# A change to a kernel

A Trainium2 kernel in raw Bass. Each change is traced through the code before it is run; then its result is given, and at the end why.

## The inputs

From the reference program:

~~~python
kernel_name = 'mk_decoder_postln_d2_seqx_r4_061b62'
~~~

The reference program's inputs, by name, type and shape:

~~~text
x: float32 [8, 256, 256]
ctx_1024: float32 [8, 256, 256]
L0_attn_norm1_w: float32 [256]
L0_attn_norm1_b: float32 [256]
L0_attn_wq: float32 [256, 256]
L0_attn_bq: float32 [256]
L0_attn_wk: float32 [256, 256]
L0_attn_bk: float32 [256]
L0_attn_wv: float32 [256, 256]
L0_attn_bv: float32 [256]
L0_attn_wg: float32 [256, 256]
L0_attn_bg: float32 [256]
L0_attn_wo: float32 [256, 256]
L0_attn_bo: float32 [256]
L0_attn_gn_w: float32 [256]
L0_attn_gn_b: float32 [256]
L0_attn_norm2_w: float32 [256]
L0_attn_norm2_b: float32 [256]
L0_attn_w_in: float32 [256, 1364]
L0_attn_b_in: float32 [1364]
L0_attn_w_out: float32 [682, 256]
L0_attn_b_out: float32 [256]
L0_xattn_w_q: float32 [256, 256]
L0_xattn_b_q: float32 [256]
L0_xattn_w_k: float32 [256, 256]
L0_xattn_b_k: float32 [256]
L0_xattn_w_v: float32 [256, 256]
L0_xattn_b_v: float32 [256]
L0_xattn_w_o: float32 [256, 256]
L0_xattn_b_o: float32 [256]
L0_ffn_W_r: float32 [256, 256]
L0_ffn_W_k: float32 [256, 256]
L0_ffn_W_v: float32 [256, 256]
L0_ffn_mu_r: float32 [256]
L0_ffn_mu_k: float32 [256]
L1_attn_W_qkv: float32 [256, 768]
L1_attn_b_qkv: float32 [768]
L1_attn_W_out: float32 [256, 256]
L1_attn_b_out: float32 [256]
L1_attn_rel_emb_k: float32 [129, 16]
L1_attn_rel_emb_v: float32 [129, 16]
L1_xattn_igate_w: float32 [4, 768]
L1_xattn_igate_b: float32 [4]
L1_xattn_fgate_w: float32 [4, 768]
L1_xattn_fgate_b: float32 [4]
L1_xattn_out_w: float32 [256]
L1_ffn_w_q: float32 [256, 2048]
L1_ffn_bn_gamma: float32 [2048]
L1_ffn_bn_beta: float32 [2048]
L1_ffn_keys: float32 [8, 64, 2, 128]
L1_ffn_down_embed: float32 [4096, 256]
L1_ffn_up_embed: float32 [4096, 256]
~~~

## The kernel

This version passes the check below. Parts that the changes do not touch are left out, as marked.

~~~python
import math
from contextlib import ExitStack
import concourse.bass as bass
from concourse import mybir
import numpy as np
P = 128
BATCHES = 8
SEQ = 256
D = 256
DC = D // P
TT = SEQ // P
HEADS = 16
# ... lines 13 to 63 left out
def turn(pe, dst, src, ident):
    for t in range(TT):
        for c in range(DC):
            last = pe.transpose(dst[:, c, t * P:t * P + P], src[:, t, c * P:c * P + P], ident[:])
    return last
def project(pe, dst, wt, src):
    for c in range(DC):
        last = pe.matmul(dst, wt[:, c], src[:, c, :], start=c == 0, stop=c == DC - 1)
    return last
def by_token(pe, dst, src, wt):
    for t in range(TT):
        for c in range(DC):
            last = pe.matmul(dst[:, t, :], src[:, c, t * P:t * P + P], wt[:, c, :],
# ... lines 77 to 93 left out
def retention_layer(nc, mem, bank, ident, room, ident_in, x_in, x_out, w, nb):
# ... lines 95 to 101 left out
    XS = 4
# ... lines 103 to 587 left out
def cross_attention_layer(nc, mem, bank, ident, room, before, x_out, w, nb):
# ... lines 589 to 594 left out
    XS = 5
# ... lines 596 to 604 left out
    xin, cT, xT = sb("xin", [XS, TT, D]), sb("cT", [2, DC, SEQ]), room(12288, 2, DC, SEQ)
# ... lines 606 to 707 left out
    def scalar(act):
# ... lines 709 to 717 left out
        for s in STEPS:
# ... lines 719 to 724 left out
            if (b := x_turn_of(s)) is not None:
# ... lines 726 to 728 left out
                nc.scalar.activation(xT[:, b % 2], tiles(work), ACT.Copy).then_inc(xT_ready, 1)
# ... lines 730 to 805 left out
    def tensor(pe):
# ... lines 807 to 886 left out
        def project_q(b, m):
# ... lines 888 to 890 left out
            for g in range(DC):
                last = project(pe, tiles(work)[:, g], wq[:, :, g * P:g * P + P], xT[:, b % 2])
# ... lines 893 to 953 left out
def channel_mix_layer(nc, mem, bank, ident, before, x_out, w, nb):
    XS = 4
# ... lines 956 to 1122 left out
def relative_attention_layer(nc, mem, bank, ident, room, yout, ident_in, x_in, x_out, w, nb):
# ... lines 1124 to 1144 left out
    XS = 6
    xin, xT = sb("xin", [XS, TT, D]), sb("xT", [2, DC, SEQ])
# ... lines 1147 to 1276 left out
    def scalar(act, beside):
# ... lines 1278 to 1294 left out
        for s in STEPS:
            if (b := x_turn_of(s - 1)) is not None:
# ... lines 1297 to 1299 left out
                nc.scalar.activation(xT[:, b % 2], tiles(bank[0]), ACT.Copy).then_inc(xT_ready, 1)
# ... lines 1301 to 1439 left out
    def tensor(pe, beside):
# ... lines 1441 to 1546 left out
        for s in STEPS:
# ... lines 1548 to 1574 left out
            if (b := project_of(s)) is not None:
# ... lines 1576 to 1579 left out
                for k, wt, done in ((0, wq, q_mm), (1, wk, k_mm)):
                    for g in range(DC):
                        last = project(pe, tiles(bank[k])[:, g], wt[:, :, g * P:g * P + P], xT[:, b % 2])
# ... lines 1583 to 1585 left out
                by_token(pe, tiles(bank[2]), xT[:, b % 2], wv).then_inc(v_mm, 1)
# ... lines 1587 to 1618 left out
def mlstm_layer(nc, front, bank, ident, room, before, later, x_out, w, nb):
# ... lines 1620 to 1643 left out
    xT = room(8192, nb, DC, SEQ)
# ... lines 1645 to 1701 left out
    def d_bank(U, k):
        return bank[HP * (U % 2) + k]
# ... lines 1704 to 1810 left out
    def scalar(act, beside):
        yield
        def keep_x(b):
            act.wait_ge(turned, b + 1)
            nc.scalar.activation(xT[:, b], tiles(turn_bank(b)), ACT.Copy).then_inc(xT_act, 1)
# ... lines 1816 to 1841 left out
        for s in STEPS:
            if (U := unit(s + 1)) is not None:
# ... lines 1844 to 1847 left out
                for k in range(HP):
                    row = NH * b + HP * pair + k
                    for t, cut in enumerate((slice(0, 256), slice(256, SPAN))):
                        last = nc.scalar.activation(decay[:, U % 2, k, cut], d_bank(U, k)[:, cut], ACT.Exp,
# ... lines 1852 to 1866 left out
    def vector(dve, beside):
        dve.wait_ge(gates_loaded, 16 * len(gate_loads))
        def keep_x(b):
            dve.wait_ge(turned, b + 1)
            dve.tensor_copy(xT[:, b], tiles(turn_bank(b))).then_inc(xT_dve, 1)
# ... lines 1872 to 1959 left out
    def tensor(pe, beside):
# ... lines 1961 to 1965 left out
                else:
                    pe.wait_ge(x_loaded[0], 16 * (nb - 3))
                x = xin[:, b]
            else:
                x = before["result"](pe, b)
            if b < 2:
                before["probs_taken"](pe, b)
            else:
                pe.wait_ge((xT_act, xT_dve)[b % 2], b // 2)
            turn(pe, tiles(turn_bank(b)), x, ident).then_inc(turned, 1)
        def add_lines(wide, b, src, first, last):
            at = GW * (b % 4)
            for k in range(DC):
                done = pe.matmul(bank[6][at:at + GW, SEQ:2 * SEQ], wide[:, k, b // 4], src[:, k],
                                 start=first and k == 0, stop=last and k == DC - 1)
            return done
        def lines_of_context(b):
            if b == 0:
                pe.wait_ge(consts, 1)
                before["dist_taken"](pe)
                pe.wait_ge(c_loaded, 16 * nb)
            add_lines(w_c, b, cT[:, b], b < 4, False)
        def lines_of_x(b):
            pe.wait_ge((xT_act, xT_dve)[b % 2], b // 2 + 1)
            done = add_lines(w_x, b, xT[:, b], False, b >= 4)
            if b == nb - 1:
                done.then_inc(lines_mm, 1)
        for k in range(FRONT):
            for b in ((0, 1), (2,), (3,), (4, 5), (), (), ())[k]:
                turn_x(b)
            for b in ((), (), (), (0, 1, 2), (3, 4, 5), (6, 7), ())[k]:
                lines_of_context(b)
            if k == 5:
                turn_x(nb - 2)
            for b in ((), (), (), (), (), (0, 1, 2, 3, 4, 5), (6,))[k]:
                lines_of_x(b)
            yield
        turn_x(nb - 1)
        lines_of_x(nb - 1)
        pe.wait_ge(gates_loaded, 16 * len(gate_loads))
        pe.wait_ge(lines_ready, 1)
        pe.matmul(bank[6][:, 0:SEQ], select[:], lines[:], start=True, stop=True).then_inc(gates_mm, 1)
        def products(U):
            b, pair = U // HP, U % HP
            if U >= 1:
                pe.wait_ge(c_ready, U)
            for t in range(TT):
                for k in range(HP):
                    at = slice(k * DH, k * DH + DH)
                    last = pe.matmul(qk_bank(k)[:, 256 * t:256 * t + 256 - P * t],
                                     cT[at, b, pair, t * P:t * P + P], xT[at, b, pair, t * P:SEQ],
                                     start=True, stop=True)
            last.then_inc(qk_mm, 1)
        def distances(U):
            b, pair = U // HP, U % HP
            if U >= 2:
                pe.wait_ge(decay_ready, U - 1)
            for k in range(HP):
                pe.matmul(d_bank(U, k)[:, 0:SPAN], minus[:, NH * b + HP * pair + k], m_parts[:],
                          start=True, stop=False)
                behind = d_bank(U, k)[:].rearrange("p (t s) -> p t s", t=TT)[:, :, 0:P]
                last = pe.matmul(behind, ident16[:], mask16[:], start=False, stop=True)
            last.then_inc(d_mm, 1)
        def outputs(U):
            b, pair = U // HP, U % HP
            pe.wait_ge(c_ready, U + 1)
            if U == 0:
                pe.wait_ge(v_loaded, 16 * TT * nb)
                pe.wait_ge(v_ones, 1)
                pe.wait_ge(percol_ready, 1)
            if b >= 1:
                pe.wait_ge(hn_part, b)
            for k in range(HP):
                h = HP * pair + k
                pe.matmul(h_bank(0)[:, h], c[:, U % 2, k, 0:P], v[:, b, 0, h], start=True, stop=True)
                pe.matmul(h_bank(1)[:, h], c[:, U % 2, k, P:256], v[:, b, 0, h], start=True, stop=False)
                last = pe.matmul(h_bank(1)[:, h], c[:, U % 2, k, 256:SPAN], v[:, b, 1, h], start=False, stop=True)
            last.then_inc(h_mm, 1)
        def columns(kind, row):
            for t in range(TT):
                at = (kind * TT + t) * R
                last = pe.transpose(bank[6][:, at:at + R], row[0:R, t * P:t * P + P], ident[0:R, 0:R])
            last.then_inc(percol_mm, 1)
        def keep_going(n):
            for _ in range(n):
                pe.matmul(d_bank(1, 0)[:], ident[:], xT[:, 0].rearrange("p c s -> p (c s)"), start=True, stop=True)
        products(0)
        keep_going(4)
        pe.wait_ge(a_ready, 1)
        columns(0, a)
        keep_going(2)
        pe.wait_ge(exact_ready, 1)
        pe.wait_ge(m_ready, 1)
        for s in STEPS:
            if (U := unit(s)) is not None and U >= 1:
                products(U)
            if (U := unit(s + 1)) is not None:
                if U == 9:
                    later["centre_taken"](pe)
                distances(U)
# ... lines 2066 to 2071 stand in the diff
    def give_x(sp, b, to, done):
        sp.wait_ge(stored[b % 2], 16 * (b // 2 + 1))
        sp.dma_start(to, batch_of(x_out, b)).then_inc(done, 16)
    def result(engine, b):
        engine.wait_ge(y_ready, b + 1)
        return yout[:, b % 2]
    def finished(engine):
        for k in range(2):
            engine.wait_ge(stored[k], 16 * (nb // 2))
    def decays_made(engine, units=UNITS):
        engine.wait_ge(decay_ready, units)
    def outputs_read(engine):
        engine.wait_ge(hn_part, nb)
    yield dict(sync=sync, gpsimd=gpsimd, scalar=scalar, vector=vector, tensor=tensor), dict(
        give_x=give_x, result=result, finished=finished, decays_made=decays_made, outputs_read=outputs_read)
def later_layers(nc, mem, bank, ident_in, x_in, x_mids, x_out, w_first, w_second, w_third, nb):
    ident = mem.enter_context(nc.sbuf_tensor("later_ident", [P, P], F32))
    FRONT_STEP = GROUPS * nb
    openings = dict(sync=(FRONT_STEP - 14, *range(FRONT_STEP - 11, FRONT_STEP - 11 + nb), FRONT_STEP - 2,
                          FRONT_STEP - 1), gpsimd=range(FRONT_STEP - 13, FRONT_STEP - 12 + nb),
                    scalar=(FRONT_STEP - 1,), vector=(FRONT_STEP - 1,), tensor=(FRONT_STEP - 1,))
    of_rel, of_mls, of_peer = {}, {}, {}
    with ExitStack() as middle:
        shared = middle.enter_context(nc.sbuf_tensor("later_shared", [P, 13312], F32))
        yout = middle.enter_context(nc.sbuf_tensor("rel_yout", [P, 2, TT, D], F32))
        def room(at, *shape):
            return shaped(shared[:, at:at + math.prod(shape)], shape)
        parts = mlstm_layer(nc, middle, bank, ident, room, of_rel, of_peer, x_mids[1], w_second, nb)
        next(parts)
        with ExitStack() as early:
            first, waits = relative_attention_layer(nc, early, bank, ident, room, yout, ident_in, x_in, x_mids[0],
                                                    w_first, nb)
        of_rel.update(waits)
        second, waits = next(parts)
        of_mls.update(waits)
        parts = peer_layer(nc, mem, bank, ident, of_mls, x_mids[1], x_out, w_third, nb)
        next(parts)
    third, waits = next(parts)
    of_peer.update(waits)
    def chained(name, engine):
        last = third[name](engine)
        def beside_mls(s):
            next(last)
        steps = second[name](engine, beside_mls)
        def beside(s):
            if s in openings[name] or s >= FRONT_STEP:
                next(steps)
        first[name](engine, beside)
        for _ in steps:
            pass
        for _ in last:
            pass
    with nc.Block() as block:
        @block.sync
        def _(sp):
            chained("sync", sp)
        @block.gpsimd
        def _(pool):
            chained("gpsimd", pool)
        @block.scalar
        def _(act):
            chained("scalar", act)
        @block.vector
        def _(dve):
            chained("vector", dve)
        @block.tensor
        def _(pe):
            chained("tensor", pe)
def peer_layer(nc, mem, bank, ident, before, x_in, x_out, w, nb):
    PH, NK, TOP = 8, 64, 8
    BLOCKS = 2 * PH
    COLS = 32
    TOKENS = nb * SEQ
    CH = 32
    PICKS = PH * TOP
    XW = D + 1
    XS = 3
    SLOTS = 16
    TILES = TT * nb
    LEAD = 12
# ... lines 2152 to 2170 left out
    xT, xcT = sb("xT", [2, DC, SEQ]), sb("xcT", [DC, SEQ])
# ... lines 2172 to 2298 left out
    def scalar(act):
        def keep_turned(m):
# ... lines 2301 to 2307 left out
            nc.scalar.activation(xT[:, m % 2], tiles(bank[2]), ACT.Copy).then_inc(xT_ready, 1)
# ... lines 2309 to 2504 left out
    def tensor(pe):
# ... lines 2506 to 2573 left out
        def go_down(d):
# ... lines 2575 to 2583 left out
            for e in range(2):
                last = project(pe, tiles(bank[3 + k % 2])[:, e], down[:, :, 2 * k + e, :], xT[:, m % 2])
# ... lines 2586 to 2680 left out
    both = np.stack([padded(w_in[:, :HID], HC * P), padded(w_in[:, HID:], HC * P)], 1)
# ... lines 2682 to 2774 left out
    ident = mem.enter_context(nc.sbuf_tensor("first_ident", [P, P], F32))
# ... lines 2776 to 2820 left out
        bank = [banks.enter_context(nc.psum_tensor(f"bank{k}", [P, 512], F32)) for k in range(8)]
# ... lines 2822 to 2851 left out
~~~

## The check

Each version is built for the chip and then run in the instruction-level simulator with its race detector on. The run must end, and the outputs must be finite and agree with the reference within bounds. A version can fail by a data race, a semaphore race, a deadlock, NaN or inf, wrong values, a read of memory that it has not written, or a refusal by the build. The simulator fills memory that was never written with NaN and refuses most reads of bytes that still belong to an earlier tile.

## Change 1, to the kernel above

~~~diff
--- before.py
+++ after.py
@@ -2066,6 +2066,7 @@
             if s == 0:
                 pe.wait_ge(floor_ready, 1)
                 columns(1, floor_row)
+                keep_going(4)
             if (U := unit(s - 1)) is not None:
                 outputs(U)
             beside(s)
~~~

### Trace

1. The diff has one hunk. In `tensor` of `mlstm_layer`, inside `if s == 0:`, it adds `keep_going(4)` after `columns(1, floor_row)`. That issues four matmuls with output `d_bank(1, 0)[:]`, stationary `ident[:]` and moving `xT[:, 0]` rearranged to 512 columns. The added calls contain no wait and no increment.

2. Which bank is it? `d_bank(U, k)` returns `bank[HP * (U % 2) + k]`. Units are split as `b, pair = U // HP, U % HP`, and `pair` indexes the DC = 2 chunks of `cT`, so HP = 2. This gives `d_bank(0, 0)` = bank 0, `d_bank(0, 1)` = bank 1, `d_bank(1, 0)` = bank 2 and `d_bank(1, 1)` = bank 3. Each bank is [128, 512] fp32, so every added matmul fills all 2 KiB per partition of bank 2.

3. Are the operands legal? `ident` is [128, 128] and `xT[:, 0]` is [128, 2, 256], which becomes 512 columns in one bank. The two earlier calls use the same shapes. `xT[:, 0]` was written by `keep_x(0)`, and `lines_of_x(0)` waits `xT_act >= 1` earlier on the PE queue. The read is therefore covered.

4. What do the earlier calls do? `keep_going(4)` after `products(0)` and `keep_going(2)` after `columns(0, a)` both stand before `for s in STEPS`, so no distances are in bank 2 yet. Their results are scratch, and `distances(1)` later begins with `start=True`, which overwrites them in the columns that it writes.

5. What does the loop put in bank 2 before the new line? Unit 0 needs `distances(unit(s + 1))` at s = -1, which writes banks 0 and 1. At s = 0, `products` is skipped because U = 0, and `distances(1)` runs. Its guard `if U >= 2` is not taken. It writes `d_bank(1, 0)[:, 0:SPAN]` with `start=True`, adds the mask, does the same in bank 3, and ends with `last.then_inc(d_mm, 1)`. Next come `floor_ready`, `columns(1, floor_row)` into bank 6, and the added writes into bank 2. The definitions of `unit` and `STEPS` are not printed; this reading follows from the `s + 1`, `s` and `s - 1` stages.

6. Who reads bank 2 for unit 1? ScalarE does: `nc.scalar.activation(decay[:, U % 2, k, cut], d_bank(U, k)[:, cut], ACT.Exp, ...)` with `U = unit(s + 1)` = 1 in its step s = 0. Its release comes from `d_mm`, incremented before the added matmuls. From that increment on, ScalarE may read bank 2 while the PE queue goes on.

7. Does some wait hold the PE until ScalarE has read bank 2? The printed guard for reusing a distance bank is `pe.wait_ge(decay_ready, U - 1)`. It first appears in `distances(2)` as `decay_ready >= 1`, and `distances(3)`, the next true writer of bank 2, waits for 2. Both come after the added line. `keep_going` itself waits for nothing.

8. Could `floor_ready` do this by accident? Its increment is in left-out lines, so its place relative to the Exp of unit 1 is not visible. It announces `floor_row`, which is not derived from the distances of unit 1. Only if ScalarE raised it after that Exp would the order exist. The waits printed for bank 2 do not give it.

9. What follows on the machine? The Trainium skill's page on PSUM says that a TensorE write and a ScalarE access to one bank and quadrant at the same time raise a collision, and that readers mostly get wrong data. If the matmuls win outright, the Exp of unit 1 sees `xT` values in place of distances. Either way the bank's contents are destroyed while their reader is outstanding.

10. Remaining places: `percol_mm` is still incremented on the last transpose, so its count is unchanged. Bank 6 is untouched by the new calls. `outputs(0)` at s = 1 uses other banks. The added matmuls depend on no further semaphore, so no new deadlock arises.

11. Ranking: the unordered write of bank 2 against ScalarE's Exp read of `d_bank(1, 0)` is met first, and wrong decays for unit 1 would come only behind it. The one doubt is the unseen place where `floor_ready` is raised. The forecast is a data race on bank 2.

Verdict before the run: it fails with a data race (chance of passing: 14 in 100).

### Result

The version failed with a data race.

~~~text
PsumBankConflict: PSUM bank conflict (core 0): Activation READ(bank2) and the earlier PE WRITE(bank2) both use PSUM bank 2, partitions 0-31, and nothing orders them: the earlier instruction is PE instruction #4431 and engine Activation is only synchronized with PE instructions through #4425.
Prior Instruction I-17145 :  PE Matmult out=[dt.float32@bank2_set:[[512, 128], [1, 512]]] in=[dt.float32@later_shared_set+8192:[[13312, 128], [1, 512]], dt.float32@later_ident_set:[[128, 128], [1, 128]]] start_tensor_calc=True stop_tensor_calc=True tile_size=(128, 128) tile_position=(0, 0) 
Current Instruction I-9051 : ACT Activation wait:S[mls_d_mm]>=2 out=[dt.float32@mls_decay_set+768:[[1536, 128], [1, 256]]] in=[dt.float32@bank2_set:[[512, 128], [1, 256]], dt.float32@mls_percol_set+2:[[128, 128], [1, 1]], 1, 0] func=ActivationFunctionType.Exp 
~~~

## Trying a fix

Step 7 found it: PE #4431 is an added `keep_going(4)` matmul filling bank 2, and the Activation is unit 1's Exp, released by `mls_d_mm` >= 2 and synchronized only through #4425. The filler needs `decay_ready` >= 2, the count that `distances(3)` requires before reusing that bank.

~~~diff
--- before.py
+++ after.py
@@ -2067,4 +2067,5 @@
                 pe.wait_ge(floor_ready, 1)
                 columns(1, floor_row)
+                pe.wait_ge(decay_ready, 2)
                 keep_going(4)
             if (U := unit(s - 1)) is not None:
~~~

The wait puts the four matmuls behind unit 1's reads of bank 2, and `distances(3)` follows on the same queue. Later increments need `distances(2)`, issued after this wait. `distances(1)` and `columns(1, floor_row)` are issued before it. The new risk is a deadlock, should ScalarE or its `beside` work need something of PE from later in step 0 before that Exp; this seems unlikely, since the Exp stands first in its step. Chance of passing: 89 in 100.

The patched version passed the check.

The pass bears out the forecast: no conflict and no deadlock in the simulator; the patched version was not run on a chip. The wait cures the fault and keeps all four matmuls. It gives up their overlap with unit 1's Exp, for both `k`, and holds the PE queue in step 0 until both are done. The increments of `decay_ready` stand in left-out lines; their meaning is read from the guard in `distances`.

## Why change 1 failed

The rule comes from the code and the message: raising `d_mm` hands the distance banks to ScalarE, and `decay_ready` gives them back. Before the change, the next PE write to bank 2 in the printed lines was `distances(3)`, behind that wait; `floor_ready` gave no such order.

The fault is real on a chip, where nothing holds the four matmuls back until the Exp has read bank 2. The PSUM page says a TensorE write meeting a ScalarE access in one bank and quadrant raises an error and mostly gives the reader wrong data. Not run.

The trace in hindsight. The forecast of a data race on bank 2 was right. Steps 6 and 7 decided it: the reader released by `d_mm`, and no printed wait on `decay_ready` before the new writes.

Step 8 left open whether `floor_ready` is raised after unit 1's Exp, and the message settles that it gives no order. Its words "not derived from the distances of unit 1" rested on left-out lines. So did step 10's "uses other banks", since `h_bank` is not printed. Step 5's use of s = -1 was inferred too; the failing reader's wait for two increments of `mls_d_mm` supports its placing of unit 1.

To carry over. When filler matmuls that write a PSUM bank are moved or added after the increment that hands that bank to another engine, check that some wait, direct or through other waits, holds them until that engine has finished with the bank, even if the same filler was harmless before the bank held live data.
